# A change to a kernel

A Trainium2 kernel in raw Bass. Each change is traced through the code before it is run; then its result is given, and at the end why.

## The inputs

From the reference program:

~~~python
kernel_name = 'mk_flamingo_gated_d1_seqx_r4_378b94'
~~~

The reference program's inputs, by name, type and shape:

~~~text
x: float32 [16, 256, 256]
ctx_1024: float32 [16, 256, 256]
g_xattn: float32 [1]
g_ffn: float32 [1]
L0_xattn_gamma_media: float32 [256]
L0_xattn_beta_media: float32 [256]
L0_xattn_gamma_lat: float32 [256]
L0_xattn_beta_lat: float32 [256]
L0_xattn_Wq: float32 [256, 1024]
L0_xattn_bq: float32 [1024]
L0_xattn_Wkv: float32 [256, 2048]
L0_xattn_bkv: float32 [2048]
L0_xattn_Wo: float32 [1024, 256]
L0_xattn_bo: float32 [256]
L0_ffn_Wg: float32 [256, 8]
L0_ffn_bg: float32 [8]
L0_ffn_W1: float32 [8, 256, 1024]
L0_ffn_b1: float32 [8, 1024]
L0_ffn_W2: float32 [8, 1024, 256]
L0_ffn_b2: float32 [8, 256]
~~~

## The kernel

This version passes the check below. Parts that the changes do not touch are left out, as marked.

~~~python
from contextlib import ExitStack
import concourse.bass as bass
from concourse import mybir
F32 = mybir.dt.float32
F32R = mybir.dt.float32r
I32 = mybir.dt.int32
U32 = mybir.dt.uint32
ALU = mybir.AluOpType
ACT = mybir.ActivationFunctionType
AX_X = mybir.AxisListType.X
P = 128
B, T, D = 16, 256, 256
H, DH = 8, 128
INNER = H * DH
KEYS = 2 * T
E, F, TOP = 8, 1024, 2
TEMP = 1.0 + 1e-06
EPS = 1e-5
SCALE = float(DH) ** -0.5
KD = D // P
TT = T // P
JT = KEYS // P
STEPS = B * H
TOKENS = B * T
TOK_TILES = TOKENS // P
PAIRS = TOKENS * TOP
SUB = 2
TILE = SUB * P
N_TILES = (PAIRS + E * (TILE - 1)) // TILE
N_SUB = N_TILES * SUB
ROW = D + E
LIST_TILES = TOKENS // P
LISTS = (E - 1) * LIST_TILES + N_SUB
HALF = INNER // 2
FT = F // P
PB = 2
PAIR_N = FT // PB
PAIR_W = PB * P
N_RAW, N_W1S, N_PH, N_HS, N_HT, N_XT, N_XG, N_YO = 2, 3, 3, 2, 3, 2, 2, 2
LAG = 2
LEAD = 2
RING = 3
A_STEP = 3
B_STEP = 0
Z_STEP = 2
R_STEP = 1
T_STEP = 3
G_STEP = 4
E_STEP = 5
W_STEP = 6
L_STEP = 7
def plan_units():
    before = [("z", (0, k)) for k in range(KD)] + [("k", 0), ("q", 0)] + [("v", (0, w)) for w in range(JT)]
    steps = []
    for i in range(STEPS + H):
        units = []
        if i + 1 < STEPS:
            units += [("k", i + 1), ("q", i + 1)]
        m, w = (i - 1) // JT + 1, (i - 1) % JT
        if i and m < 2 * B:
            units.append(("v", (m, w)))
        if 1 <= i <= STEPS:
            units.append(("o", i - 1))
        b, h = i // H, i % H
        if h == Z_STEP and b + 1 < B:
            units += [("z", (b + 1, k)) for k in range(KD)]
        if h == T_STEP and b >= 1:
            units.append(("t", b - 1))
        if h == G_STEP and b >= 1:
            units.append(("g", b - 1))
        if h == W_STEP and b >= 1:
            units.append(("r", b - 1))
        steps.append(units)
    return before, steps
class Later:
    def __init__(self, eng, sem):
        self.eng, self.sem, self.n = eng, sem, 0
    def mark(self, instruction):
        self.n += 1
        instruction.then_inc(self.sem, 1)
    def wait(self):
        self.eng.wait_ge(self.sem, self.n)
def product(pe, out, left, right, start, stop, **kw):
    (lh, ll), (rh, rl) = left, right
    pe.matmul(out, ll, rh, start=start, stop=False, **kw)
    pe.matmul(out, lh, rl, start=False, stop=False, **kw)
    return pe.matmul(out, lh, rh, start=False, stop=stop, **kw)
def build(nc, A):
    before, steps = plan_units()
    order = before + [u for s in steps for u in s]
# ... lines 91 to 95 left out
    with ExitStack() as top:
        def sem(name):
            return top.enter_context(nc.semaphore(name))
        def alloc(stack, name, shape, dt=F32):
            return stack.enter_context(nc.sbuf_tensor(name, shape, dt))
# ... lines 101 to 103 left out
        lists = dict(
# ... lines 105 to 107 left out
            first=alloc(top, "first", [P, E]),
            row=alloc(top, "row", [P, 1], I32),
            token=alloc(top, "token", [P, N_SUB], I32),
            expert=alloc(top, "expert", [P, N_SUB], I32),
# ... lines 112 to 115 left out
        )
        pair = ("hi", "lo")
        with ExitStack() as second:
            w2_raw = alloc(second, "w2_raw", [P, E, FT, D])
        with ExitStack() as third:
            work = dict(
                w2=[alloc(third, f"w2_{s}", [P, E, FT, D], F32R) for s in ("lo", "hi")][::-1],
                b2=alloc(third, "b2", [P, E * D]),
                w1s=[[alloc(third, f"w1s{i}_{s}", [P, KD, PAIR_W], F32R) for s in pair] for i in range(N_W1S)],
                hs=[alloc(third, f"hs{i}", [P, PB, TILE]) for i in range(N_HS)],
                ht=[[alloc(third, f"ht{i}_{s}", [P, PB, TILE], F32R) for s in pair] for i in range(N_HT)],
                xt=[[alloc(third, f"xt{i}_{s}", [P, KD, TILE], F32R) for s in pair] for i in range(N_XT)],
                yo=[alloc(third, f"yo{i}", [P, SUB, D]) for i in range(N_YO)],
                w1_raw=[alloc(third, "w1_raw1", [P, KD, F])],
                xg=[[alloc(third, f"xg{i}_{s}", [P, ROW]) for s in range(SUB)] for i in range(N_XG)],
                w1_raw0=alloc(third, "w1_raw0", [P, KD, F]),
                b1_raw=alloc(third, "b1_raw", [P, P]),
                ge=alloc(third, "ge", [P, E - 1, N_SUB]),
                expf=alloc(third, "expf", [P, N_SUB]),
                names=alloc(third, "names", [P, P]),
                w2_raw=w2_raw,
            )
            work["w1_raw"].insert(0, work["w1_raw0"])
        dram = dict(
            xhat=nc.dram_tensor("xhat_rows", (TOKENS + P, ROW), F32, kind="Internal").ap(),
            lists=nc.dram_tensor("expert_lists", (LISTS, P), F32, kind="Internal").ap(),
        )
        sems = dict(
            x2st=[sem(f"x2_stored{i}") for i in range(2)],
            rowst=[sem(f"rows_stored{i}") for i in range(2)],
            pad=sem("padding_rows"),
            listed=sem("listed"),
            row=sem("row_ready"),
            b1=sem("b1_in"),
            b2=sem("b2_in"),
            w1=[sem(f"w1_in{i}") for i in range(N_RAW)],
            w2=[sem(f"w2_in{e}") for e in range(E)],
        )
        programs = {name: [] for name in ("sync", "gpsimd", "scalar", "tensor", "vector")}
        def program(name):
            return programs[name].append
        with ExitStack() as first:
# ... lines 158 to 177 left out
            )
            attention(nc, program, A, sem, sems, alloc, early, step, work, lists, ident, iota8, lane, dram,
                      before, steps, number, hi_number, read_number)
        experts(nc, program, A, sem, sems, work, lists, ident, iota8, dram)
        with nc.Block() as block:
            @block.sync
            def _(sp):
                for part in programs["sync"]:
                    part(sp)
            @block.gpsimd
            def _(pool):
                for part in programs["gpsimd"]:
                    part(pool)
            @block.scalar
            def _(act):
                for part in programs["scalar"]:
                    part(act)
            @block.tensor
            def _(pe):
                for part in programs["tensor"]:
                    part(pe)
            @block.vector
            def _(dve):
                for part in programs["vector"]:
                    part(dve)
def w2_view(A, e):
    return A["L0_ffn_W2"][e].rearrange("(g p) d -> p g d", p=P)
def attention(nc, program, A, sem, sems, alloc, early, step, work, lists, ident, iota8, lane, dram,
              before, steps, number, hi_number, read_number):
    with ExitStack() as ctx:
        def sb(name, shape, dt=F32):
            return alloc(ctx, name, shape, dt)
        def bank(name):
            return ctx.enter_context(nc.psum_tensor(name, [P, 512], F32))
        wkv, wq, kvt, zt, z = (early[n] for n in ("wkv", "wq", "kvt", "zt", "z"))
        wo = [sb(f"wo_{s}", [P, H, D], F32R) for s in ("hi", "lo")]
# ... lines 214 to 252 left out
        kv_raw, q_raw, o_raw, v_sb, pt, probs, kt, qt, ot = (
            step[n] for n in ("kv_raw", "q_raw", "o_raw", "v_sb", "pt", "probs", "kt", "qt", "ot"))
        iota_t, ids, place, first, row = (lists[n] for n in ("iota_t", "ids", "place", "first", "row"))
        onehot = sb("onehot", [P, TOP, E, TT])
        chosen = sb("chosen", [P, E, TT])
# ... lines 258 to 272 left out
        ring = [bank(f"ring{i}") for i in range(RING)]
# ... lines 274 to 302 left out
        s_x2, s_rows, s_gap, s_egap = sem("x2"), sem("rows"), sem("gap"), sem("egap")
        s_x2st, s_rowst, s_pad, s_listed, s_row = (sems[n] for n in ("x2st", "rowst", "pad", "listed", "row"))
        s_padz, s_chosen, s_place, s_routing = sem("padding_zero"), sem("chosen"), sem("places"), sem("routing_consts")
        s_dve, s_pool = sem("dve_self"), sem("pool_self")
        N_ROUTING = 6
        N_PAD = 2 + -(-LISTS // P)
        N_AFFINE, N_BIAS, N_SMALL = 4, 3, TT + 3
        def wait_read(eng, unit):
            eng.wait_ge(s_aread if unit[0] in "zt" else s_read, read_number[unit] + 1)
        ov = A["out"][0:TOKENS, :].rearrange("(b t p) d -> b p t d", t=TT, p=P)
        rv = dram["xhat"][0:TOKENS, :].rearrange("(b t p) d -> b p t d", t=TT, p=P)
        pieces = []
        for c, name in enumerate("kv"):
            cols = slice(c * INNER, (c + 1) * INNER)
            for k in range(KD):
                pieces.append((name + str(k), A["L0_xattn_Wkv"][k * P:(k + 1) * P, cols], kv_raw[:, k, cols],
                               [w[:, k, cols] for w in wkv], "dve" if name == "k" else "pool"))
        for k in range(KD):
            pieces.insert(KD + k, ("q" + str(k), A["L0_xattn_Wq"][k * P:(k + 1) * P, :], q_raw[:, k, :],
# ... lines 322 to 326 left out
        def hi_weights(act, kinds):
            for name, _, raw, (hi, _), _ in pieces:
                if name[0] in kinds:
                    act.wait_ge(s_win[name], 16)
                    act.activation(hi, raw, ACT.Copy).then_inc(s_whi, 1)
        def lo_weights(eng, who, kind):
            for n, (name, _, raw, (hi, lo), by) in enumerate(pieces):
                if name[0] == kind and by == who:
                    eng.wait_ge(s_whi, n + 1)
                    eng.tensor_tensor(lo, raw, hi.bitcast(F32), ALU.subtract).then_inc(s_wlo[who], 1)
        def weights_split(eng, kind):
            by = [p[4] for p in pieces]
            last = max(n for n, p in enumerate(pieces) if p[0][0] == kind)
            eng.wait_ge(s_wlo[by[last]], by[:last + 1].count(by[last]))
        order = before + [u for s in steps for u in s]
        @program("sync")
        def _(sp):
            def load(c):
                if c >= 3:
                    sp.wait_ge(s_x2, c - 2)
                sp.dma_start(x_raw[c % 3][:, :, :],
                             A["x"][c].rearrange("(t p) d -> p t d", p=P)).then_inc(s_x[c % 3], 16)
                if c >= 2:
                    sp.wait_ge(s_cused, c - 1)
                sp.dma_start(c_raw[c % 2][:, :, :],
                             A["ctx_1024"][c].rearrange("(t p) d -> p t d", p=P)).then_inc(s_c[c % 2], 16)
            def load_weights(kinds):
                for name, src, raw, _, _ in pieces:
                    if name[0] in kinds:
                        sp.dma_start(raw, src).then_inc(s_win[name], 16)
            load(0)
            load_weights("k")
# ... lines 359 to 372 left out
            for t in range(TT):
                sp.dma_start(bo[:, t, :], A["L0_xattn_bo"].partition_broadcast(P)).then_inc(s_small, 16)
            sp.dma_start(bg[:, :], A["L0_ffn_bg"].partition_broadcast(P)).then_inc(s_small, 16)
            sp.dma_start(gate[:, 0:1], A["g_xattn"].partition_broadcast(P)).then_inc(s_small, 16)
            sp.dma_start(gate[:, 1:2], A["g_ffn"].partition_broadcast(P)).then_inc(s_small, 16)
            def used(kinds):
                for kind in kinds:
                    sp.wait_ge(s_full, max(number[u] for u in number if u[0] == kind) + 1)
            def load_w2(e):
                sp.dma_start(work["w2_raw"][:, e, :, :], w2_view(A, e)).then_inc(sems["w2"][e], 16)
            sp.wait_ge(s_padz, 1)
            sp.dma_start(dram["xhat"][TOKENS:, :], rows[0][:, 0, :]).then_inc(s_pad, 16)
            sp.dma_start(A["out"][TOKENS:, :], rows[0][:, 0, 0:D]).then_inc(s_pad, 16)
            sp.wait_ge(s_routing, N_ROUTING)
            for r in range(0, LISTS, P):
                n = min(P, LISTS - r)
                sp.dma_start(dram["lists"][r:r + n, :], pad_ids[0:n, :]).then_inc(s_pad, 16)
            load(2)
            sp.dma_start(work["b1_raw"][0:E * FT, :], A["L0_ffn_b1"].rearrange("e (g p) -> (e g) p", p=P))\
                .then_inc(sems["b1"], 16)
            for b in range(B):
                if b == B - 1:
                    sp.dma_start(work["w1_raw"][0][:, :, :], A["L0_ffn_W1"][0].rearrange("(k p) f -> p k f", p=P))\
                        .then_inc(sems["w1"][0], 16)
                    sp.wait_ge(s_kvt, B)
                    load_w2(0)
                    used("kqv")
                    for e in range(1, E):
                        load_w2(e)
                sp.wait_ge(s_x2, b + 1)
                sp.dma_start(ov[b], x2[b % 2][:, :, :]).then_inc(s_x2st[b % 2], 16)
                if b + 3 < B:
                    load(b + 3)
                sp.wait_ge(s_rows, b + 1)
                sp.dma_start(rv[b], rows[b % 2][:, :, :]).then_inc(s_rowst[b % 2], 16)
        @program("gpsimd")
        def _(pool):
            own = Later(pool, s_pool)
            pool.memset(ident[:, :], 0.0).then_inc(s_ident0, 1)
            pool.memset(minus_half[:, :], -0.5).then_inc(s_const, 1)
            pool.iota(iota8[:, :], [[1, E]], base=0, channel_multiplier=0,
                      allow_small_or_imprecise_dtypes=True).then_inc(s_const, 1)
            pool.wait_ge(s_ident0, 1)
            pool.affine_select(out=ident[:, :], in_=ident[:, :], compare_op=ALU.not_equal, fill=1.0,
                               base=0, pattern=[[-1, P]], channel_multiplier=1).then_inc(s_ident, 1)
            pool.wait_ge(s_const, 2)
            pool.memset(rows[0][:, 0, :], 0.0).then_inc(s_padz, 1)
            def rstd(norm, out, mv, n, ready, count, done):
                pool.wait_ge(ready, count)
                own.mark(pool.tensor_scalar(ve[norm][:, 0:n], mv[:, 0:n, 1], EPS, 1.0, ALU.add, ALU.mult))
                own.wait()
                pool.tensor_tensor(out[:, 0:n], ve[norm][:, 0:n], minus_half[:, 0:n], ALU.pow).then_inc(done, 1)
            def negate(mv):
                own.mark(pool.tensor_scalar(mv[:, :, 0], mv[:, :, 0], -1.0, 0.0, ALU.mult, ALU.add))
            def norm(out, src, mv, rs, n):
                return pool.tensor_scalar(out, src, mv[:, n, 0:1], rs[:, n:n + 1], ALU.add, ALU.mult)
# ... lines 429 to 442 left out
            def prepare_b(c):
                rstd("b", rs_b, mv_b, TT, s_mvb, c + 1, s_rsb)
                negate(mv_b)
                own.wait()
                pool.wait_ge(s_rsb, c + 1)
                for t in range(TT):
                    last = norm(z[:, TT + t, :], xh[:, t, :], mv_b, rs_b, t)
                last.then_inc(s_z, 1)
# ... lines 451 to 463 left out
                def iota(out, base, pattern, per_partition):
                    pool.iota(out, pattern, base=base, channel_multiplier=per_partition,
                              allow_small_or_imprecise_dtypes=True).then_inc(s_routing, 1)
# ... lines 467 to 475 left out
            def list_tokens(b):
                pool.wait_ge(s_place, b + 1)
                pool.wait_ge(s_pad, 16 * N_PAD)
                for k in range(TOP):
                    for t in range(TT):
                        q = k * TT + t
                        pool.indirect_dma_start(
                            out=dram["lists"].rearrange("l (p o) -> (l p) o", o=1),
                            out_offset=bass.IndirectOffsetOnAxis(ap=place[:, q:q + 1].bitcast(U32), axis=0),
                            in_=ids[:, TT * b + t:TT * b + t + 1], in_offset=None,
                        ).then_inc(s_listed, 16)
            def split_kv(c):
                wait_read(pool, ("z", (c, KD - 1)))
                if c >= 2:
                    pool.wait_ge(s_full, number["q", H * (c - 1) - 1] + 1)
                    pool.wait_ge(s_full, number["v", (2 * (c - 2) + 1, JT - 1)] + 1)
                hi, lo = kvt[c % 2]
                own.mark(pool.tensor_copy(hi[:, :, :], zt[:, :, :]))
                own.wait()
                pool.tensor_tensor(lo[:, :, :], zt[:, :, :], hi[:, :, :].bitcast(F32), ALU.subtract)\
                    .then_inc(s_kvt, 1)
            def normalise(n):
                pool.wait_ge(s_rsum, n + 1)
                for t in range(TT):
                    last = pool.tensor_scalar(probs[n % 2][:, t, :], probs[n % 2][:, t, :],
                                              rsum[:, n % 2, t:t + 1], 1.0, ALU.mult, ALU.mult)
                last.then_inc(s_norm, 1)
# ... lines 503 to 507 left out
            for i in range(STEPS + H):
                b, h = i // H, i % H
                if i < STEPS:
                    normalise(i)
                if h == A_STEP and b + 2 < B:
                    prepare_a(b + 2)
                if h == B_STEP and b + 1 < B:
                    prepare_b(b + 1)
                if h == Z_STEP and b + 1 < B:
                    split_kv(b + 1)
                if h == R_STEP and b >= 1:
                    norm_rows(b - 1)
                if h == L_STEP and b >= 1:
                    list_tokens(b - 1)
        @program("scalar")
        def _(act):
            hi_weights(act, "kqv")
            act.wait_ge(s_affine, 16 * N_AFFINE)
            def hi_part(kind, at):
# ... lines 527 to 533 left out
                elif kind == "o":
                    ins = act.activation(ot[at % 2][0][:, :], src[:, 0:T], ACT.Identity, bias=bv[:, at % H:at % H + 1])
                else:
                    m, w = at
                    ins = act.activation(v_sb[m % 2][0][:, w, :], src[:, :], ACT.Copy)
                ins.then_inc(s_hi, 1)
            def exp(n, t):
                act.wait_ge(s_max, n + 1)
                act.activation(probs[n % 2][:, t, :], score[t][:, :], ACT.Exp, scale=SCALE,
                               bias=nbias[:, n % 2, t:t + 1],
                               accum_out=ssum[:, n % 2, t:t + 1]).then_inc(s_exp, 1)
# ... lines 545 to 558 left out
            for n, u in enumerate(before):
                if n == KD:
                    act.wait_ge(s_aread, KD)
                    act.activation(kvt[0][0][:, :, :], zt[:, :, :], ACT.Copy).then_inc(s_kvt0, 1)
                    hi_weights(act, "o")
                    act.wait_ge(s_bias, 16 * N_BIAS)
# ... lines 565 to 567 left out
            for i in range(STEPS + H):
                units = [u for u in steps[i] if u in hi_number]
                if 1 <= i <= STEPS:
                    for t in range(2):
                        act.wait_ge(s_turn, 2 * (i - 1) + t + 1)
                        act.activation(pt[0][:, 2 * t:2 * t + 2, :],
                                       turn[t][:, :].rearrange("p (j i) -> p j i", j=2), ACT.Copy).then_inc(s_pthi, 1)
                for u in units:
                    if u[0] == "k":
# ... lines 577 to 645 left out
            def scores(n):
                wait_read(pe, ("q", n))
                if n:
                    pe.wait_ge(s_exp, TT * n)
                for t in range(TT):
                    product(pe, score[t][:, :], [s[:, t * P:(t + 1) * P] for s in qt[n % 2]],
                            [s[:, :] for s in kt[n % 2]], True, True).then_inc(s_score, 1)
            def turn_probs(n):
                pe.wait_ge(s_norm, n + 1)
                if n:
                    pe.wait_ge(s_ptlo, 2 * n)
                for t in range(2):
                    for j in range(2):
                        for q in range(TT):
                            last = pe.transpose(turn[t][:, j * T + q * P:j * T + (q + 1) * P],
                                                probs[n % 2][:, q, (2 * t + j) * P:(2 * t + j + 1) * P], ident[:, :])
                    last.then_inc(s_turn, 1)
            def out_proj(n):
                b, h = n // H, n % H
                wait_read(pe, ("o", n))
                if h == 0 and b:
                    pe.wait_ge(s_projr, b)
                for t in range(TT):
                    last = product(pe, proj[:, t * D:(t + 1) * D], [s[:, t * P:(t + 1) * P] for s in ot[n % 2]],
                                   [s[:, h, :] for s in wo], h == 0 and t == 0, h == H - 1,
                                   skip_group_check=True)
                if h == H - 1:
                    last.then_inc(s_proj, 1)
# ... lines 674 to 694 left out
        def _(dve):
            own = Later(dve, s_dve)
            def moments(name, tiles, mv, done, used, turn, at=0):
                dve.wait_ge(used, turn)
                for n, t in enumerate(tiles, at):
                    own.mark(dve.bn_stats(stats[name][:, n, :], t))
                own.wait()
                for n in range(at, at + len(tiles)):
                    last = dve.bn_aggr(mv[:, n, :], stats[name][:, n, :])
                last.then_inc(done, 1)
            def prepare_a(c, only=None):
                if only != 1:
                    dve.wait_ge(s_x[c % 3], 16 * (c // 3 + 1))
                    moments("a", [x_raw[c % 3][:, t, :] for t in range(TT)], mv_a, s_mva, s_cused, c)
                if only != 0:
                    dve.wait_ge(s_c[c % 2], 16 * (c // 2 + 1))
                    moments("a", [c_raw[c % 2][:, t, :] for t in range(TT)], mv_a, s_mva, s_cused, c, TT)
            def prepare_b(c):
                dve.wait_ge(s_xh, c + 1)
                moments("b", [xh[:, t, :] for t in range(TT)], mv_b, s_mvb, s_z, c)
            def read_unit(kind, at):
                n = number[kind, at]
                src = ring[n % RING]
                if (kind, at) in hi_number:
# ... lines 719 to 728 left out
                    if kind == "v":
                        m, w = at
                        hi, lo = v_sb[m % 2]
                        dve.tensor_tensor(lo[:, w, :], src[:, :], hi[:, w, :].bitcast(F32), ALU.subtract)\
                            .then_inc(s_read, 1)
                    else:
                        dve.scalar_tensor_tensor(out=lo[:, :], in0=part, scalar=bias, in1=hi[:, :].bitcast(F32),
                                                 op0=ALU.add, op1=ALU.subtract).then_inc(s_read, 1)
                    return
                dve.wait_ge(s_full, n + 1)
                if kind == "g":
                    dve.tensor_tensor(gates[:, :, :], src[:, 0:TT * E].rearrange("p (t e) -> p t e", t=TT),
                                      bg[:, :].unsqueeze(1).to_broadcast([P, TT, E]), ALU.add).then_inc(s_read, 1)
                else:
                    dve.tensor_copy(counts[:, :, :, :], src[:, 0:2 * E * TT].rearrange("p (c e t) -> p c e t", c=2, t=TT))\
                        .then_inc(s_read, 1)
            def largest(b):
                dve.wait_ge(s_read, read_number["g", b] + 1)
                own.mark(dve.tensor_scalar(gates[:, :, :], gates[:, :, :], 1.0 / TEMP, None, ALU.mult))
                own.wait()
                for t in range(TT):
                    own.mark(dve.max(top8[:, t, :], gates[:, t, :]))
                own.wait()
                if b:
                    dve.wait_ge(s_egap, b)
                dve.tensor_tensor(gap[:, :], top8[:, :, 1], top8[:, :, 0], ALU.subtract).then_inc(s_gap, 1)
# ... lines 755 to 785 left out
            def find_rows():
                def do(instruction):
                    own.mark(instruction)
                    own.wait()
                own.wait()
                do(dve.tensor_scalar(tiles_i[:, :], start[:, :], float(TILE - 1), None, ALU.add))
                do(dve.tensor_scalar(tiles_i[:, :], tiles_i[:, :], TILE.bit_length() - 1, None,
                                     ALU.logical_shift_right))
                do(dve.tensor_copy(tiles[:, :], tiles_i[:, :]))
                do(dve.scalar_tensor_tensor(out=tiles[:, :], in0=iota8[:, :], scalar=-float(LIST_TILES // SUB),
                                            in1=tiles[:, :], op0=ALU.mult, op1=ALU.add))
                do(dve.tensor_scalar(tiles[:, :], tiles[:, :], 1.0, float(SUB), ALU.max, ALU.mult))
                own.mark(dve.tensor_scalar(extra[:, :], tiles[:, 0:E - 1], -1.0, float(LIST_TILES), ALU.mult, ALU.add))
                do(dve.tensor_tensor_scan(first[:, :], tiles[:, :], zero[:, :], 0.0, ALU.add, ALU.add))
                do(dve.tensor_scalar(gone[:, :], first[:, 0:E - 1], lane[:, 0:1], None, ALU.is_le))
                do(dve.scalar_tensor_tensor(out=gone[:, :], in0=gone[:, :], scalar=1.0, in1=extra[:, :],
                                            op0=ALU.mult, op1=ALU.mult, accum_out=skipped[:, :]))
                dve.tensor_tensor(row[:, :], lane[:, :], skipped[:, :], ALU.add).then_inc(s_row, 1)
            def weigh(b):
                dve.wait_ge(s_egap, b + 1)
                own.mark(dve.tensor_scalar(wsum[:, :], egap[:, :], 1.0, None, ALU.add))
                own.wait()
                own.mark(dve.reciprocal(w12[:, :, 0], wsum[:, :]))
                own.wait()
                own.mark(dve.tensor_tensor(w12[:, :, 1], w12[:, :, 0], egap[:, :], ALU.mult))
                own.wait()
                own.mark(dve.tensor_scalar(w12[:, :, :], w12[:, :, :], tgate[:, 1:2], None, ALU.mult))
                own.wait()
                for t in range(TT):
                    own.mark(dve.tensor_scalar(wtmp[:, t, :], onehot[:, 0, :, t], w12[:, t, 0:1], None, ALU.mult))
                own.wait()
                for t in range(TT):
                    last = dve.scalar_tensor_tensor(out=rows[b % 2][:, t, D:ROW], in0=onehot[:, 1, :, t],
                                                    scalar=w12[:, t, 1:2], in1=wtmp[:, t, :],
                                                    op0=ALU.mult, op1=ALU.add)
                last.then_inc(s_rows, 1)
            def residual(b):
                dve.wait_ge(s_proj, b + 1)
                dve.tensor_tensor(y[:, :, :], proj[:, :].rearrange("p (t d) -> p t d", t=TT), bo[:, :, :], ALU.add)\
                    .then_inc(s_projr, 1)
                dve.wait_ge(s_projr, b + 1)
                if b >= 2:
                    dve.wait_ge(s_x2st[b % 2], 16 * (b // 2))
                dve.scalar_tensor_tensor(out=x2[b % 2][:, :, :], in0=y[:, :, :], scalar=tgate[:, 0:1],
                                         in1=x_raw[b % 3][:, :, :], op0=ALU.mult, op1=ALU.add).then_inc(s_x2, 1)
                dve.wait_ge(s_x2, b + 1)
                moments("c", [x2[b % 2][:, t, :] for t in range(TT)], mv_c, s_mvc, s_xn, b)
            def maximum(n):
                for t in range(TT):
                    dve.wait_ge(s_score, TT * n + t + 1)
                    own.mark(dve.tensor_reduce(smax[:, n % 2, t:t + 1], score[t][:, :], AX_X, ALU.max))
                own.wait()
                dve.tensor_scalar(nbias[:, n % 2, :], smax[:, n % 2, :], -SCALE, None, ALU.mult).then_inc(s_max, 1)
            def reciprocal_sum(n):
                dve.wait_ge(s_exp, TT * (n + 1))
                dve.reciprocal(rsum[:, n % 2, :], ssum[:, n % 2, :]).then_inc(s_rsum, 1)
# ... lines 842 to 861 left out
            for i in range(STEPS + H):
# ... lines 863 to 869 left out
                                          turn[t][:, :].rearrange("p (j i) -> p j i", j=2),
                                          pt[0][:, 2 * t:2 * t + 2, :].bitcast(F32), ALU.subtract)\
                            .then_inc(s_ptlo, 1)
                for u in steps[i]:
                    if u[0] in "kq":
                        read_unit(*u)
                if i < STEPS:
                    reciprocal_sum(i)
                for u in steps[i]:
                    if u[0] in "vogr":
                        read_unit(*u)
                if h in (A_STEP - 1, A_STEP) and b + 2 < B:
                    prepare_a(b + 2, h - A_STEP + 1)
                if h == B_STEP and b + 1 < B:
                    prepare_b(b + 1)
                if b >= 1:
                    for at, part in ((R_STEP, residual), (G_STEP, largest), (E_STEP, choose), (W_STEP, weigh),
                                     (L_STEP, find_places)):
                        if h == at:
                            part(b - 1)
            find_rows()
def experts(nc, program, A, sem, sems, work, lists, ident, iota8, dram):
    with ExitStack() as ctx:
        def bank(name):
            return ctx.enter_context(nc.psum_tensor(name, [P, 512], F32))
        w2_raw, w2, b2, w1_raw, w1s, hs, ht, xt, yo, ge, expf, names, xg, b1_raw = (
            work[n] for n in ("w2_raw", "w2", "b2", "w1_raw", "w1s", "hs", "ht", "xt", "yo", "ge", "expf", "names",
                              "xg", "b1_raw"))
        token, expert, mine, first, iota_t, row, wcol, wjunk, b1t = (
            lists[n] for n in ("token", "expert", "mine", "first", "iota_t", "row", "wcol", "wjunk", "b1t"))
        px = [bank(f"px{i}") for i in range(2)]
        ph = [bank(f"ph{i}") for i in range(N_PH)]
        py = [bank(f"py{i}") for i in range(2)]
        turned = bank("turned")
        N_PAIRS = N_TILES * PAIR_N
        W2_PIECES = E * PAIR_N
        W2_EARLY = 2 * PAIR_N
        s_g = [sem(f"gathered{i}") for i in range(N_XG)]
        s_names, s_turned, s_token, s_tables, s_b1t = (
            sem("names_in"), sem("names_turned"), sem("token_ready"), sem("tables"), sem("b1_turned"))
        s_w1hi, s_w1lo, s_w2hi, s_w2lo = sem("w1_hi"), sem("w1_lo"), sem("w2_hi"), sem("w2_lo")
        s_px, s_xhi, s_xlo = sem("x_turned"), sem("xt_hi"), sem("xt_lo")
        s_ph, s_silu, s_hhi, s_hlo = sem("hidden"), sem("hidden_act"), sem("ht_hi"), sem("ht_lo")
        s_l2, s_pyr, s_w, s_yo, s_add = sem("y_pair"), sem("y_read"), sem("w_ready"), sem("y_out"), sem("added")
        s_warm = sem("table_warm")
        def expert_of(eng, t):
            return eng.value_load(expert[0:1, SUB * t:SUB * t + 1], min_val=0, max_val=E - 1)
        def w2_piece(q):
            e, j = divmod(q, PAIR_N)
            blocks = slice(PB * j, PB * (j + 1))
            return e, w2_raw[:, e, blocks, :], w2[0][:, e, blocks, :], w2[1][:, e, blocks, :]
        @program("sync")
        def _(sp):
            sp.wait_ge(sems["row"], 1)
            sp.dma_start(b2[:, :], A["L0_ffn_b2"].rearrange("e d -> (e d)").partition_broadcast(P))\
                .then_inc(sems["b2"], 16)
            sp.wait_ge(s_tables, 3)
            for t in range(1, N_TILES):
                e = expert_of(sp, t)
                if t >= N_RAW:
                    sp.wait_ge(s_w1lo, PAIR_N * (t - N_RAW + 1))
                sp.dma_start(w1_raw[t % N_RAW][:, :, :],
                             A["L0_ffn_W1"][bass.ds(e, 1), :, :].rearrange("o (k p) f -> p (o k) f", p=P))\
                    .then_inc(sems["w1"][t % N_RAW], 16)
        @program("gpsimd")
        def _(pool):
            def gather(t, s):
                if t >= N_XG:
                    pool.wait_ge(s_px, t - N_XG + 1)
                    pool.wait_ge(s_w, SUB * (t - N_XG + 1))
                u = SUB * t + s
                pool.indirect_dma_start(
                    out=xg[t % N_XG][s][:, :], out_offset=None, in_=dram["xhat"],
                    in_offset=bass.IndirectOffsetOnAxis(ap=token[:, u:u + 1].bitcast(U32), axis=0),
                ).then_inc(s_g[t % N_XG], 16)
            def scatter(t, s):
                u = SUB * t + s
                pool.wait_ge(s_yo, u + 1)
                if u:
                    pool.wait_ge(s_add, 16 * u)
                pool.indirect_dma_start(
                    out=A["out"], out_offset=bass.IndirectOffsetOnAxis(ap=token[:, u:u + 1].bitcast(U32), axis=0),
                    in_=yo[t % N_YO][:, s, :], in_offset=None, compute_op=ALU.add,
                ).then_inc(s_add, 16)
            def w1_hi(n):
                t, j = divmod(n, PAIR_N)
                pool.wait_ge(sems["w1"][t % N_RAW], 16 * (t // N_RAW + 1))
                if n >= N_W1S:
                    pool.wait_ge(s_ph, n - N_W1S + 1)
                pool.tensor_copy(w1s[n % N_W1S][0][:, :, :], w1_raw[t % N_RAW][:, :, j * PAIR_W:(j + 1) * PAIR_W])\
                    .then_inc(s_w1hi, 1)
            pool.wait_ge(sems["row"], 1)
            pool.wait_ge(sems["listed"], 16 * TOP * TT * B)
            pool.indirect_dma_start(
                out=names[0:N_SUB, 0:P], out_offset=None, in_=dram["lists"],
                in_offset=bass.IndirectOffsetOnAxis(ap=row[0:N_SUB, :].bitcast(U32), axis=0),
            ).then_inc(s_names, 16)
            for n in range(LEAD):
                w1_hi(n)
            for i in range(2):
                pool.wait_ge(sems["x2st"][i], 16 * (B // 2))
                pool.wait_ge(sems["rowst"][i], 16 * (B // 2))
            pool.wait_ge(s_token, 1)
            for t in range(N_XG):
                for s in range(SUB):
                    gather(t, s)
            for n in range(N_PAIRS + PAIR_N):
                t, j = divmod(n, PAIR_N)
                if n + LEAD < N_PAIRS:
                    w1_hi(n + LEAD)
                if j % 2 == 0 and t + N_XG < N_TILES:
                    gather(t + N_XG, j // 2)
                if j == 3 and t >= 1:
                    scatter(t - 1, 0)
                if j == 1 and t >= 2:
                    scatter(t - 2, 1)
            scatter(N_TILES - 1, 1)
            pool.wait_ge(s_add, 16 * N_SUB)
        @program("tensor")
        def _(pe):
            def turn_x(t):
                pe.wait_ge(s_g[t % N_XG], 16 * SUB * (t // N_XG + 1))
                if t >= 2:
                    pe.wait_ge(s_xlo, t - 1)
                for k in range(KD):
                    for s in range(SUB):
                        last = pe.transpose(px[t % 2][:, (k * SUB + s) * P:(k * SUB + s + 1) * P],
                                            xg[t % N_XG][s][:, k * P:(k + 1) * P], ident[:, :])
                last.then_inc(s_px, 1)
            def hidden(n):
                t, j = divmod(n, PAIR_N)
                if j == 0:
                    pe.wait_ge(s_xlo, t + 1)
                pe.wait_ge(s_w1lo, n + 1)
                if n >= N_PH:
                    pe.wait_ge(s_silu, n - N_PH + 1)
                for g in range(PB):
                    for k in range(KD):
                        last = product(pe, ph[n % N_PH][:, g * TILE:(g + 1) * TILE],
                                       [s[:, k, g * P:(g + 1) * P] for s in w1s[n % N_W1S]],
                                       [s[:, k, :] for s in xt[t % N_XT]], k == 0, k == KD - 1)
                last.then_inc(s_ph, 1)
            def out(n, e):
                t, j = divmod(n, PAIR_N)
                pe.wait_ge(s_hlo, n + 1)
                if t < E:
                    pe.wait_ge(s_w2lo, n + 1)
                if j == 0 and t >= 2:
                    pe.wait_ge(s_pyr, t - 1)
                for g in range(PB):
                    right = [s[:, bass.ds(e, 1), PB * j + g, :].rearrange("p o d -> p (o d)") for s in w2]
                    for s in range(SUB):
                        last = product(pe, py[t % 2][:, s * D:(s + 1) * D],
                                       [h[:, g, s * P:(s + 1) * P] for h in ht[n % N_HT]], right,
                                       j == 0 and g == 0 and s == 0, j == PAIR_N - 1 and g == PB - 1,
                                       skip_group_check=True)
                last.then_inc(s_l2, 1)
            pe.wait_ge(sems["b1"], 16)
            pe.wait_ge(sems["row"], 1)
            pe.transpose(turned[:, 0:E * FT], b1_raw[0:E * FT, :], ident[0:E * FT, 0:E * FT]).then_inc(s_b1t, 1)
            pe.wait_ge(s_names, 16)
            pe.transpose(py[1][:, 0:N_SUB], names[0:N_SUB, 0:P], ident[0:N_SUB, 0:N_SUB]).then_inc(s_turned, 1)
            turn_x(0)
            pe.wait_ge(s_tables, 3)
            e = {}
            for n in range(N_PAIRS + LAG):
                t, j = divmod(n, PAIR_N)
                if n < N_PAIRS:
                    if j == 0:
                        e[t] = expert_of(pe, t)
                    if j == 1 and t + 1 < N_TILES:
                        turn_x(t + 1)
                    hidden(n)
                if n >= LAG:
                    out(n - LAG, e[(n - LAG) // PAIR_N])
        @program("vector")
        def _(dve):
            def lo_x(t):
                dve.wait_ge(s_xhi, t + 1)
                hi, lo = xt[t % N_XT]
                dve.tensor_tensor(lo[:, :, :], px[t % 2][:, :].rearrange("p (k t) -> p k t", k=KD),
                                  hi[:, :, :].bitcast(F32), ALU.subtract).then_inc(s_xlo, 1)
            def w1_lo(n):
                t, j = divmod(n, PAIR_N)
                dve.wait_ge(s_w1hi, n + 1)
                hi, lo = w1s[n % N_W1S]
                dve.tensor_tensor(lo[:, :, :], w1_raw[t % N_RAW][:, :, j * PAIR_W:(j + 1) * PAIR_W],
                                  hi[:, :, :].bitcast(F32), ALU.subtract).then_inc(s_w1lo, 1)
            def w2_lo(q):
                _, raw, hi, lo = w2_piece(q)
                dve.wait_ge(s_w2hi, q + 1)
                dve.tensor_tensor(lo, raw, hi.bitcast(F32), ALU.subtract).then_inc(s_w2lo, 1)
            def lo_h(n):
                dve.wait_ge(s_hhi, n + 1)
                hi, lo = ht[n % N_HT]
                dve.tensor_tensor(lo[:, :, :], hs[n % N_HS][:, :, :], hi[:, :, :].bitcast(F32), ALU.subtract)\
                    .then_inc(s_hlo, 1)
            def take_weights(t):
                dve.wait_ge(s_g[t % N_XG], 16 * SUB * (t // N_XG + 1))
                for s in range(SUB):
                    u = SUB * t + s
                    if u:
                        dve.wait_ge(s_w, u)
                    dve.scalar_tensor_tensor(out=wjunk[:, :], in0=xg[t % N_XG][s][:, D:ROW], scalar=1.0,
                                             in1=mine[:, u, :], op0=ALU.mult, op1=ALU.mult,
                                             accum_out=wcol[:, u:u + 1]).then_inc(s_w, 1)
            def finish(t):
                e = expert_of(dve, t)
                dve.wait_ge(s_l2, PAIR_N * (t + 1))
                if t == 0:
                    dve.wait_ge(sems["b2"], 16)
                if t >= N_YO:
                    dve.wait_ge(s_add, 16 * SUB * (t - N_YO + 1))
                dve.tensor_tensor(yo[t % N_YO][:, :, :], py[t % 2][:, :].rearrange("p (s d) -> p s d", s=SUB),
                                  b2[:, bass.ds(e * D, D)].unsqueeze(1).to_broadcast([P, SUB, D]), ALU.add)\
                    .then_inc(s_pyr, 1)
                dve.wait_ge(s_pyr, t + 1)
                for s in range(SUB):
                    u = SUB * t + s
                    dve.wait_ge(s_w, u + 1)
                    dve.tensor_scalar(yo[t % N_YO][:, s, :], yo[t % N_YO][:, s, :], wcol[:, u:u + 1], None, ALU.mult)\
                        .then_inc(s_yo, 1)
            dve.wait_ge(sems["row"], 1)
            dve.tensor_tensor(ge[:, :, :], iota_t[:, :].unsqueeze(1).to_broadcast([P, E - 1, N_SUB]),
                              first[:, 0:E - 1].unsqueeze(2).to_broadcast([P, E - 1, N_SUB]), ALU.is_ge)\
                .then_inc(s_tables, 1)
            dve.wait_ge(s_tables, 1)
            dve.tensor_reduce(expf[:, :], ge[:, :, :].rearrange("p e t -> p t e"), AX_X, ALU.add).then_inc(s_tables, 1)
            dve.wait_ge(s_tables, 2)
            dve.tensor_copy(expert[:, :], expf[:, :]).then_inc(s_tables, 1)
            dve.tensor_tensor(mine[:, :, :], iota8[:, :].unsqueeze(1).to_broadcast([P, N_SUB, E]),
                              expf[:, :].unsqueeze(2).to_broadcast([P, N_SUB, E]), ALU.is_equal).then_inc(s_tables, 1)
            dve.wait_ge(s_b1t, 1)
            dve.tensor_copy(b1t[:, :], turned[:, 0:E * FT]).then_inc(s_b1t, 1)
            for q in range(PAIR_N):
                w2_lo(q)
            for n in range(LEAD):
                w1_lo(n)
            dve.wait_ge(s_turned, 1)
            dve.tensor_copy(token[:, :], py[1][:, 0:N_SUB]).then_inc(s_token, 1)
            for q in range(PAIR_N, W2_EARLY):
                w2_lo(q)
            dve.wait_ge(s_tables, 4)
            lo_x(0)
            take_weights(0)
            for n in range(N_PAIRS + PAIR_N):
                t, j = divmod(n, PAIR_N)
                if n + LEAD < N_PAIRS:
                    w1_lo(n + LEAD)
                if j == 2 and t + 1 < N_TILES:
                    lo_x(t + 1)
                    take_weights(t + 1)
                if n < N_PAIRS:
                    lo_h(n)
                if W2_EARLY + n < W2_PIECES:
                    w2_lo(W2_EARLY + n)
                if j == 2 and t >= 1:
                    finish(t - 1)
        @program("scalar")
        def _(act):
            def hi_x(t):
                act.wait_ge(s_px, t + 1)
                if t >= N_XT:
                    act.wait_ge(s_ph, PAIR_N * (t - N_XT + 1))
                act.activation(xt[t % N_XT][0][:, :, :], px[t % 2][:, :].rearrange("p (k t) -> p k t", k=KD), ACT.Copy)\
                    .then_inc(s_xhi, 1)
            def w2_hi(q):
                e, raw, hi, _ = w2_piece(q)
                act.wait_ge(sems["w2"][e], 16)
                act.activation(hi, raw, ACT.Copy).then_inc(s_w2hi, 1)
            def silu(n, e):
                j = n % PAIR_N
                act.wait_ge(s_ph, n + 1)
                if n >= N_HS:
                    act.wait_ge(s_hlo, n - N_HS + 1)
                for g in range(PB):
                    last = act.activation(hs[n % N_HS][:, g, :], ph[n % N_PH][:, g * TILE:(g + 1) * TILE], ACT.Silu,
                                          bias=b1t[:, bass.ds(e * FT + (PB * j + g), 1)])
                last.then_inc(s_silu, 1)
            def hi_h(n):
                act.wait_ge(s_silu, n + 1)
                if n >= N_HT:
                    act.wait_ge(s_l2, n - N_HT + 1)
                act.activation(ht[n % N_HT][0][:, :, :], hs[n % N_HS][:, :, :], ACT.Copy).then_inc(s_hhi, 1)
            act.wait_ge(sems["row"], 1)
            act.activation(wjunk[:, :], iota8[:, :], ACT.Silu).then_inc(s_warm, 1)
            for q in range(W2_EARLY):
                w2_hi(q)
            hi_x(0)
            act.wait_ge(s_tables, 3)
            act.wait_ge(s_b1t, 2)
            e = {}
            for n in range(N_PAIRS):
                t, j = divmod(n, PAIR_N)
                if j == 0:
                    e[t] = expert_of(act, t)
                if j == 2 and t + 1 < N_TILES:
                    hi_x(t + 1)
                silu(n, e[t])
                hi_h(n)
                if W2_EARLY + n < W2_PIECES:
                    w2_hi(W2_EARLY + n)
_INS = ['x', 'ctx_1024', 'g_xattn', 'g_ffn', 'L0_xattn_gamma_media', 'L0_xattn_beta_media', 'L0_xattn_gamma_lat',
        'L0_xattn_beta_lat', 'L0_xattn_Wq', 'L0_xattn_bq', 'L0_xattn_Wkv', 'L0_xattn_bkv', 'L0_xattn_Wo',
        'L0_xattn_bo', 'L0_ffn_Wg', 'L0_ffn_bg', 'L0_ffn_W1', 'L0_ffn_b1', 'L0_ffn_W2', 'L0_ffn_b2']
def kernel(**inputs):
    import numpy as np
    import concourse.bacc as bacc
    from concourse.bass_utils import run_bass_kernel_spmd
    nc = bacc.Bacc("TRN2", target_bir_lowering=False, num_devices=1)
    arrays, aps = {}, {}
    for name in _INS:
        a = np.ascontiguousarray(inputs[name])
        arrays["in_" + name] = a
        aps[name] = nc.dram_tensor("in_" + name, a.shape, mybir.dt.from_np(a.dtype), kind="ExternalInput").ap()
    aps["out"] = nc.dram_tensor("out_rows", (TOKENS + P, D), F32, kind="ExternalOutput").ap()
    build(nc, aps)
    got = run_bass_kernel_spmd(nc, [arrays], core_ids=[0]).results[0]["out_rows"]
    return got[0:TOKENS].reshape(B, T, D)
~~~

## The check

Each version is built for the chip and then run in the instruction-level simulator with its race detector on. The run must end, and the outputs must be finite and agree with the reference within bounds. A version can fail by a data race, a semaphore race, a deadlock, NaN or inf, wrong values, a read of memory that it has not written, or a refusal by the build. The simulator fills memory that was never written with NaN and refuses most reads of bytes that still belong to an earlier tile.

## Change 1, to the kernel above

~~~diff
--- before.py
+++ after.py
@@ -40,6 +40,7 @@
 LAG = 2
 LEAD = 2
 RING = 3
+W2_FIRST = 4
 A_STEP = 3
 B_STEP = 0
 Z_STEP = 2
@@ -397,7 +398,7 @@
                     sp.wait_ge(s_kvt, B)
                     load_w2(0)
                     used("kqv")
-                    for e in range(1, E):
+                    for e in range(1, W2_FIRST):
                         load_w2(e)
                 sp.wait_ge(s_x2, b + 1)
                 sp.dma_start(ov[b], x2[b % 2][:, :, :]).then_inc(s_x2st[b % 2], 16)
@@ -885,9 +886,10 @@
                 if b >= 1:
                     for at, part in ((R_STEP, residual), (G_STEP, largest), (E_STEP, choose), (W_STEP, weigh),
                                      (L_STEP, find_places)):
-                        if h == at:
+                        if h == at and not (part is weigh and b == B):
                             part(b - 1)
             find_rows()
+            weigh(B - 1)
 def experts(nc, program, A, sem, sems, work, lists, ident, iota8, dram):
     with ExitStack() as ctx:
         def bank(name):
@@ -903,7 +905,7 @@
         turned = bank("turned")
         N_PAIRS = N_TILES * PAIR_N
         W2_PIECES = E * PAIR_N
-        W2_EARLY = 2 * PAIR_N
+        W2_EARLY = W2_FIRST * PAIR_N
         s_g = [sem(f"gathered{i}") for i in range(N_XG)]
         s_names, s_turned, s_token, s_tables, s_b1t = (
             sem("names_in"), sem("names_turned"), sem("token_ready"), sem("tables"), sem("b1_turned"))
@@ -920,17 +922,22 @@
             return e, w2_raw[:, e, blocks, :], w2[0][:, e, blocks, :], w2[1][:, e, blocks, :]
         @program("sync")
         def _(sp):
-            sp.wait_ge(sems["row"], 1)
-            sp.dma_start(b2[:, :], A["L0_ffn_b2"].rearrange("e d -> (e d)").partition_broadcast(P))\
-                .then_inc(sems["b2"], 16)
-            sp.wait_ge(s_tables, 3)
-            for t in range(1, N_TILES):
+            def load_w1(t):
                 e = expert_of(sp, t)
                 if t >= N_RAW:
                     sp.wait_ge(s_w1lo, PAIR_N * (t - N_RAW + 1))
                 sp.dma_start(w1_raw[t % N_RAW][:, :, :],
                              A["L0_ffn_W1"][bass.ds(e, 1), :, :].rearrange("o (k p) f -> p (o k) f", p=P))\
                     .then_inc(sems["w1"][t % N_RAW], 16)
+            sp.wait_ge(s_tables, 3)
+            sp.wait_ge(s_g[0], 16 * SUB)
+            load_w1(1)
+            sp.dma_start(b2[:, :], A["L0_ffn_b2"].rearrange("e d -> (e d)").partition_broadcast(P))\
+                .then_inc(sems["b2"], 16)
+            for e in range(W2_FIRST, E):
+                sp.dma_start(w2_raw[:, e, :, :], w2_view(A, e)).then_inc(sems["w2"][e], 16)
+            for t in range(N_RAW, N_TILES):
+                load_w1(t)
         @program("gpsimd")
         def _(pool):
             def gather(t, s):
@@ -945,27 +952,22 @@
             def scatter(t, s):
                 u = SUB * t + s
                 pool.wait_ge(s_yo, u + 1)
-                if u:
-                    pool.wait_ge(s_add, 16 * u)
+                if t:
+                    pool.wait_ge(s_add, 16 * SUB * t)
                 pool.indirect_dma_start(
                     out=A["out"], out_offset=bass.IndirectOffsetOnAxis(ap=token[:, u:u + 1].bitcast(U32), axis=0),
                     in_=yo[t % N_YO][:, s, :], in_offset=None, compute_op=ALU.add,
                 ).then_inc(s_add, 16)
-            def w1_hi(n):
-                t, j = divmod(n, PAIR_N)
-                pool.wait_ge(sems["w1"][t % N_RAW], 16 * (t // N_RAW + 1))
-                if n >= N_W1S:
-                    pool.wait_ge(s_ph, n - N_W1S + 1)
-                pool.tensor_copy(w1s[n % N_W1S][0][:, :, :], w1_raw[t % N_RAW][:, :, j * PAIR_W:(j + 1) * PAIR_W])\
-                    .then_inc(s_w1hi, 1)
+            def w2_hi(q):
+                e, raw, hi, _ = w2_piece(q)
+                pool.wait_ge(sems["w2"][e], 16)
+                pool.tensor_copy(hi, raw).then_inc(s_w2hi, 1)
             pool.wait_ge(sems["row"], 1)
             pool.wait_ge(sems["listed"], 16 * TOP * TT * B)
             pool.indirect_dma_start(
                 out=names[0:N_SUB, 0:P], out_offset=None, in_=dram["lists"],
                 in_offset=bass.IndirectOffsetOnAxis(ap=row[0:N_SUB, :].bitcast(U32), axis=0),
             ).then_inc(s_names, 16)
-            for n in range(LEAD):
-                w1_hi(n)
             for i in range(2):
                 pool.wait_ge(sems["x2st"][i], 16 * (B // 2))
                 pool.wait_ge(sems["rowst"][i], 16 * (B // 2))
@@ -975,15 +977,14 @@
                     gather(t, s)
             for n in range(N_PAIRS + PAIR_N):
                 t, j = divmod(n, PAIR_N)
-                if n + LEAD < N_PAIRS:
-                    w1_hi(n + LEAD)
-                if j % 2 == 0 and t + N_XG < N_TILES:
-                    gather(t + N_XG, j // 2)
+                if j == 0 and t + N_XG < N_TILES:
+                    for s in range(SUB):
+                        gather(t + N_XG, s)
                 if j == 3 and t >= 1:
-                    scatter(t - 1, 0)
-                if j == 1 and t >= 2:
-                    scatter(t - 2, 1)
-            scatter(N_TILES - 1, 1)
+                    for s in range(SUB):
+                        scatter(t - 1, s)
+                if W2_EARLY + n < W2_PIECES:
+                    w2_hi(W2_EARLY + n)
             pool.wait_ge(s_add, 16 * N_SUB)
         @program("tensor")
         def _(pe):
@@ -1101,13 +1102,11 @@
                               expf[:, :].unsqueeze(2).to_broadcast([P, N_SUB, E]), ALU.is_equal).then_inc(s_tables, 1)
             dve.wait_ge(s_b1t, 1)
             dve.tensor_copy(b1t[:, :], turned[:, 0:E * FT]).then_inc(s_b1t, 1)
-            for q in range(PAIR_N):
-                w2_lo(q)
             for n in range(LEAD):
                 w1_lo(n)
             dve.wait_ge(s_turned, 1)
             dve.tensor_copy(token[:, :], py[1][:, 0:N_SUB]).then_inc(s_token, 1)
-            for q in range(PAIR_N, W2_EARLY):
+            for q in range(W2_EARLY):
                 w2_lo(q)
             dve.wait_ge(s_tables, 4)
             lo_x(0)
@@ -1137,6 +1136,13 @@
                 e, raw, hi, _ = w2_piece(q)
                 act.wait_ge(sems["w2"][e], 16)
                 act.activation(hi, raw, ACT.Copy).then_inc(s_w2hi, 1)
+            def w1_hi(n):
+                t, j = divmod(n, PAIR_N)
+                act.wait_ge(sems["w1"][t % N_RAW], 16 * (t // N_RAW + 1))
+                if n >= N_W1S:
+                    act.wait_ge(s_ph, n - N_W1S + 1)
+                act.activation(w1s[n % N_W1S][0][:, :, :], w1_raw[t % N_RAW][:, :, j * PAIR_W:(j + 1) * PAIR_W],
+                               ACT.Copy).then_inc(s_w1hi, 1)
             def silu(n, e):
                 j = n % PAIR_N
                 act.wait_ge(s_ph, n + 1)
@@ -1153,6 +1159,8 @@
                 act.activation(ht[n % N_HT][0][:, :, :], hs[n % N_HS][:, :, :], ACT.Copy).then_inc(s_hhi, 1)
             act.wait_ge(sems["row"], 1)
             act.activation(wjunk[:, :], iota8[:, :], ACT.Silu).then_inc(s_warm, 1)
+            for n in range(LEAD):
+                w1_hi(n)
             for q in range(W2_EARLY):
                 w2_hi(q)
             hi_x(0)
@@ -1163,12 +1171,12 @@
                 t, j = divmod(n, PAIR_N)
                 if j == 0:
                     e[t] = expert_of(act, t)
+                if n + LEAD < N_PAIRS:
+                    w1_hi(n + LEAD)
                 if j == 2 and t + 1 < N_TILES:
                     hi_x(t + 1)
                 silu(n, e[t])
                 hi_h(n)
-                if W2_EARLY + n < W2_PIECES:
-                    w2_hi(W2_EARLY + n)
 _INS = ['x', 'ctx_1024', 'g_xattn', 'g_ffn', 'L0_xattn_gamma_media', 'L0_xattn_beta_media', 'L0_xattn_gamma_lat',
         'L0_xattn_beta_lat', 'L0_xattn_Wq', 'L0_xattn_bq', 'L0_xattn_Wkv', 'L0_xattn_bkv', 'L0_xattn_Wo',
         'L0_xattn_bo', 'L0_ffn_Wg', 'L0_ffn_bg', 'L0_ffn_W1', 'L0_ffn_b1', 'L0_ffn_W2', 'L0_ffn_b2']
~~~

### Trace

1. Hunks in diff order.
 - `W2_FIRST = 4` is added; sync's early loop loads w2 experts 1..3 instead of 1..7.
 - DVE's last `weigh` (b=15) moves behind `find_rows()`, so after the `s_row` increment.
 - `W2_EARLY` goes from 8 to 16 pieces.
 - The expert sync program waits for `s_tables` 3 and `s_g[0]` 32, then loads W1 tile 1, b2, w2 experts 4..7 and W1 tiles 2..38.
 - `scatter` waits per tile on `s_add`.
 - Pool loses `w1_hi` and gains `w2_hi`; its loop issues gathers and scatters in pairs.
 - DVE does `w1_lo(0..1)` and the token copy before `w2_lo(0..15)`.
 - Act gains `w1_hi` and loses the late `w2_hi`.

2. Early w2 loads: do all eight experts arrive once? Sync issues e=0, then 1..3, later `range(W2_FIRST, E)` = 4..7, each on its own `sems["w2"][e]`. `w2_raw` is allocated and released before `third`, whose first allocation is w2 lo of the same shape, so the lo subtraction runs in place, after hi has read raw (`s_w2hi`). Experts 4..7 are neither read nor written by that path before their load. Closed.

3. Moved `weigh(15)`: `sems["row"]` >= 1 no longer means that DVE has finished attention. `weigh` still reads onehot, egap, w12 and tgate and writes wtmp and `rows[1]`.
 - Act after row writes w1s hi 0 and 1 and w2 hi experts 0..3. Offsets from the common base: w2 lo is 0–64 KiB, w2 hi 64–128, b2 128–136, w1s 136–148.
 - The attention names under the first part are the early weights and step buffers, with wo allocated first inside `attention`. The weigh buffers follow wo and undisplayed lines. The exact offsets depend on omitted lines, so no overlap can be shown.
 - Gathers into xg wait for `rowst`, which follows `s_rows`. xt follows the gathers, and W1 tile 1 and b2 follow `s_tables` on DVE, after `weigh` is issued, plus `s_g[0]`, which needs rows stored. Those are closed.
 - `find_rows` writes none of weigh's printed operands. `find_places` is partly left out. No fault is shown here.

4. Does the moved weigh stall sync? Sync's last pass waits for `s_rows` 16. DVE reaches `weigh` after `find_rows` without needing any expert-phase sync work; its `s_egap` 16 comes from attention. Pool's wait on `rowst` then completes. Closed.

5. New sync wait `s_g[0]` >= 32: it needs gathers (0,0) and (0,1). They need the token copy, which needs `w1_lo(0..1)`, Act `w1_hi(0..1)` and the W1 tile 0 load issued in attention. None depends on the new sync loads. Can gather(2) fill the count early? It waits for `s_w` 2, set by `take_weights(0)` after `s_g[0]` 32. Closed, no semaphore ambiguity.

6. `s_w2hi` now has two incrementers. Act supplies 1..16; Pool begins with q=16 at n=0. Could Pool count before Act? At n=0 `gather(2, s)` comes first and waits for `s_w` 2. DVE reaches `take_weights(0)` only after `w2_lo(15)`, hence after `s_w2hi` 16. Closed. Pool's `tensor_copy` reads and writes SBUF, legal for that engine; the last trip is n=15, q=31.

7. W1 on Act: at n, `w1_hi(n+2)` waits for `s_ph` n, i.e. hidden(n-1), already possible. n=0 makes piece 2 and waits for nothing new. At n=2 it makes piece 4 from tile 1, loaded by sync with no wait on Act. At n=6 it makes piece 8 from tile 2, whose reload waits for `s_w1lo` 4, and DVE's lo follows hi. The last piece is 155 at n=153. w1s slot reuse waits for the PE read three pieces back. Closed.

8. Deadlock check on Pool's order. At n=4t+3 `scatter(t-1, 0)` and `(t-1, 1)` wait for `s_yo` 2t-1 and 2t, from DVE `finish(t-1)` at n=4t+2. That needs `w2_lo(16+4t+2)`, whose hi Pool made one trip earlier. The `s_l2` value 4t needs PE out(4t-1), issued at PE trip 4t+1, with W1 piece 4t+1 long split. The last trip, n=159, has t=39, j=3 and scatters tile 38; the closing wait is 16*78. No cycle.

9. The scatter wait: before, scatter u waited for `s_add` 16*u, all earlier scatters. Now both halves of tile t wait for 32*t only, so scatter(t,1) starts with scatter(t,0) in flight, both with `compute_op=ALU.add` into `A["out"]`. The wait targets are unambiguous, since tile t+1 starts only at 32*(t+1).
 - Do two halves share a destination row? Real tokens do not: one expert's tile holds each token once.
 - Padding: `lists` is prefilled with `pad_ids`, and out has only P=128 rows past TOKENS. N_TILES = (8192+8*255)//256 = 39, the worst case.
 - Any expert remainder of 1..128 leaves sub 1 all padding and sub 0 partly so; any tile beyond the needed ones has both halves all padding. Ordinary routing leaves such a remainder or a tile beyond the needed ones, so it gives such tiles.
 - A fully padded half names 128 entries in the 128-row padding area. With distinct indices inside one DMA, it covers every padding row, whichever half's order; the other half's padding rows are among them. The omitted `pad_ids` line cannot create more rows.

10. Does the queue order them? The Trainium skill's DMA page says two DMAs through one engine are not ordered and that an accumulating DMA next to another access of the same bytes must wait for the earlier semaphore. Between the halves only `s_yo` and 32*t are awaited; neither covers half 0's write. Two read-modify-writes of the same DRAM rows are therefore unordered. Their values are probably zero and the rows are cut off by `got[0:TOKENS]`, so finite wrong values would not follow.
 `list_tokens` also issues unawaited indirect writes, but its places are meant to be distinct, so it does not answer this.

11. Weighing: deadlock, semaphore counts and operands close. The moved `weigh` is only an open overlap. The one shown fault is the dropped half-to-half wait, on padding rows. A data race in DRAM `out` is forecast; doubt remains on whether the detector resolves indirect rows on one queue.

Verdict before the run: it fails with a data race (chance of passing: 42 in 100).

### Result

The version failed with a data race.

~~~text
RaceCondition: Single-core race (core 0)
READ(out_rows) without proper synchronization with prior op WRITE(out_rows) that updates added to 112, but this READ only waited on added >= 96. Both are SDMA packets (numbered per (queue, engine) ring, over the whole run, in the order their producers registered them): prior is packet #85 on SWDGE queue 0 (qPoolDynamic) engine 2; current is packet #86 on SWDGE queue 0 (qPoolDynamic) engine 2: same ring (engine 2), but no packet from #85 up to (not including) #86 carries DMB, and a bit on the later packet itself orders nothing before it. Remedy: DMB on the earlier packet (or one between them) i [cut]
Prior Instruction I-2153 :  PL DMACopy out=[dt.float32@out_rows_set:[[256, 4224], [1, 256]]] in=[dt.float32@yo1_set:[[512, 128], [1, 256]], dt.uint32@token_set+6:[[78, 128], [1, 1]], R[Pool_last_index_2151]] queue=qPoolDynamic mode=Copy oob_is_err=True cce_op=AluOpType.add single_packet=False ant_dge_precooked=False  update:S[added]+=16
Current Instruction I-2158 :  PL DMACopy out=[dt.float32@out_rows_set:[[256, 4224], [1, 256]]] in=[dt.float32@yo1_set+256:[[512, 128], [1, 256]], dt.uint32@token_set+7:[[78, 128], [1, 1]], R[Pool_last_index_2156]] queue=qPoolDynamic mode=Copy oob_is_err=True cce_op=AluOpType.add single_packet=False ant_dge_precooked=False  update:S[added]+=16
~~~

## Trying a fix

Steps 9 and 10 found it. The message, cut in its remedy, shows tile 3: prior I-2153 (`token_set+6`, u=6) raises `added` to 112, while current I-2158 (`token_set+7`, u=7) waited only for 96. Each half needs `16 * u` before it starts; pairing can stay.

~~~diff
--- before.py
+++ after.py
@@ -953,6 +953,6 @@
                 u = SUB * t + s
                 pool.wait_ge(s_yo, u + 1)
-                if t:
-                    pool.wait_ge(s_add, 16 * SUB * t)
+                if u:
+                    pool.wait_ge(s_add, 16 * u)
                 pool.indirect_dma_start(
                     out=A["out"], out_offset=bass.IndirectOffsetOnAxis(ap=token[:, u:u + 1].bitcast(U32), axis=0),
~~~

For u=7 the wait becomes 112, so the accumulate of u=6 has landed before it starts, and the same holds for all 78 halves. The paired call sites remain. The added wait depends only on a DMA already issued, so it closes no cycle, and every increment stays in order. A hidden fault in later tiles or the overlap left open for the moved `weigh` is the remaining risk; the run got past that stage to tile 3, so it weighs little. Chance of passing: 92 in 100.

The patched version passed the check.

The patched version passed, and its one hunk was tested alone; it was not run on a chip. The wait cures the fault: each accumulate after the first now follows the completion of the one before it. It gives up the overlap of a tile's two scatters and keeps their paired issue at `j == 3`. The forecast's "for all 78 halves" should be 77, since u=0 has no earlier scatter and waits for none.

## Why change 1 failed

The rule that decides this is on the DMA page of the Trainium skill: two DMAs through one engine are not ordered, and an accumulate must wait for the semaphore of an earlier DMA that accesses the same bytes. Before the change, `pool.wait_ge(s_add, 16 * u)` protected these lines.

On a chip the unordered read-modify-write can lose an addition. If, as the code suggests, each expert lists a token once, only rows past `TOKENS` are shared. `got[0:TOKENS]` drops those, so the returned result would likely be intact (not run). `pad_ids` and `find_places` are not fully printed.

The trace in hindsight. Steps 9 and 10 decided it, with the dropped half-to-half wait.

Step 9 is false in "Any expert remainder of 1..128 leaves sub 1 all padding and sub 0 partly so". At 128, sub 0 is full, so both halves share padding only for 1..127.

Step 7 is false in "loaded by sync with no wait on Act". `load_w1(1)` waits through `s_g[0]` and the token copy on Act's `s_w1hi` 2.

The result settles that one queue does not order the two scatters. The moved `weigh` that step 3 left open stays in the patched version, which passed, so the check found no fault in it. Step 6's shared `s_w2hi` was ordered as argued. The padding rows rested on the unprinted `pad_ids`.

To carry over. When a wait between an accumulating DMA and another DMA is dropped or coarsened, as here from each DMA to each tile, check whether the DMAs that it no longer separates can touch the same bytes, padding rows included, because sharing a queue does not order the later one's read after the earlier one's write.
